# A change to a kernel

A Trainium2 kernel in raw Bass. Each change is traced through the code before it is run; then its result is given, and at the end why.

## The inputs

The reference program's inputs, by name, type and shape:

~~~text
x: float32 [2, 2048, 512]
ctx_1024: float32 [2, 77, 512]
cond_1024: float32 [2, 512]
L0_xcond_Wq: float32 [512, 512]
L0_xcond_bq: float32 [512]
L0_xcond_Wkv: float32 [512, 1024]
L0_xcond_bkv: float32 [1024]
L0_xcond_Wp: float32 [512, 512]
L0_xcond_bp: float32 [512]
L0_xcond_Wss_q: float32 [512, 1024]
L0_xcond_bss_q: float32 [1024]
L0_xcond_Wss_kv: float32 [512, 1024]
L0_xcond_bss_kv: float32 [1024]
L1_xcond_ada_w: float32 [512, 3072]
L1_xcond_ada_b: float32 [3072]
L1_xcond_qkv_w: float32 [512, 1536]
L1_xcond_qkv_b: float32 [1536]
L1_xcond_self_o_w: float32 [512, 512]
L1_xcond_self_o_b: float32 [512]
L1_xcond_norm2_g: float32 [512]
L1_xcond_norm2_b: float32 [512]
L1_xcond_q_w: float32 [512, 512]
L1_xcond_q_b: float32 [512]
L1_xcond_kv_w: float32 [512, 1024]
L1_xcond_kv_b: float32 [1024]
L1_xcond_cross_o_w: float32 [512, 512]
L1_xcond_cross_o_b: float32 [512]
L1_xcond_mlp_w1: float32 [512, 2048]
L1_xcond_mlp_b1: float32 [2048]
L1_xcond_mlp_w2: float32 [2048, 512]
L1_xcond_mlp_b2: float32 [512]
~~~

## The kernel

This version passes the check below. Parts that the changes do not touch are left out, as marked.

~~~python
from contextlib import ExitStack
import numpy as np
import concourse.bass as bass
from concourse import mybir
F32 = mybir.dt.float32
F32R = mybir.dt.float32r
ALU = mybir.AluOpType
ACT = mybir.ActivationFunctionType
AX = mybir.AxisListType
P = 128
B, T, C = 2, 2048, 512
S = 77
HEADS, DH = 16, 32
HID = 4 * C
KT = C // P
HT = HID // P
W = 512
CHUNKS = T // W
TT = W // P
GH = P // DH
GROUPS = HEADS // GH
SCALE = DH ** -0.5
PARTS = [(0, 0), (0, 1), (1, 0)]
DMA = 16
MODS = (2 + 2 + 6 + 1) * KT
def channels(ap):
    return ap.rearrange("(t p) n -> p t n", p=P)
def column(ap):
    return ap.rearrange("(t p) -> p t", p=P)
def chunk_after(i, b):
    return (i, 1) if b == 0 else (i + 1, 0)
def conditioning(nc, d, mod, gates, kv):
    NS, NA = 2 * C // P, 6 * C // P
    with nc.cleanup_on_exit(), ExitStack() as ctx:
        sb = lambda n, s, t=F32: ctx.enter_context(nc.sbuf_tensor("cn_" + n, s, t))
        sem = lambda n: nc.alloc_semaphore("cn_" + n)
        ps = ctx.enter_context(nc.psum_tensor("cn_ps", [P, 8, W], F32))
# ... lines 38 to 68 left out
        SMALL = 15
        @block.sync
        def _(sp):
            with nc.allow_non_contiguous_dma(reason="short vectors, once"):
# ... lines 73 to 76 left out
                for o, n, name in ((0, NS, "L0_xcond_bss_q"), (NS, NS, "L0_xcond_bss_kv"), (2 * NS, NA, "L1_xcond_ada_b")):
                    sp.dma_start(bias[:, o:o + n], column(d[name])).then_inc(small_in, DMA)
                for a, name in enumerate(("L0_xcond_bkv", "L1_xcond_kv_b")):
                    sp.dma_start(kbias[:, a], column(d[name][0:C])).then_inc(small_in, DMA)
                    sp.dma_start(vbias[:, a], d[name][C:2 * C].partition_broadcast(S)).then_inc(small_in, DMA)
# ... lines 82 to 84 left out
                sp.dma_start(mod[:, 2 * NS + NA:2 * NS + NA + KT, 1], column(d["L1_xcond_norm2_b"])).then_inc(small_in, DMA)
            for a, name in enumerate(("L0_xcond_Wss_q", "L0_xcond_Wss_kv")):
                sp.dma_start(wss[:, a], channels(d[name])).then_inc(wss_in, DMA)
            for a, name in enumerate(("L0_xcond_Wkv", "L1_xcond_kv_w")):
                sp.dma_start(wkv[:, a], channels(d[name])).then_inc(wkv_in, DMA)
            sp.dma_start(ada[:], channels(d["L1_xcond_ada_w"])).then_inc(ada_in, DMA)
            sp.wait_ge(split, 2)
            sp.wait_ge(v_out, 2 * B)
            for a in range(2):
                for b in range(B):
                    for part, t in ((0, khi), (1, klo)):
                        sp.dma_start(kv[a][0][part, b].rearrange("(t p) s -> p t s", p=P), t[:, a, b].bitcast(F32)).then_inc(stored, DMA)
                    sp.dma_start(kv[a][1][b], vf[:, a, b]).then_inc(stored, DMA)
            sp.wait_ge(g_out, 2 * B)
# ... lines 99 to 102 left out
        def _(pe):
# ... lines 104 to 120 left out
            pe.wait_ge(wkv_in, DMA * 2)
            for n, a in enumerate((1, 0)):
                pe.wait_ge(ctx_out, 1 if a == 1 else 1 + B)
                for b in range(B):
# ... lines 125 to 155 left out
        def _(act):
# ... lines 157 to 160 left out
            act.activation(rstd[:], mv[:, :, 1], ACT.Sqrt, bias=epst[:, 0:1]).then_inc(sqrt_done, 1)
            for n, a in enumerate((1, 0)):
                for b in range(B):
                    act.wait_ge(k_done, n * B + b + 1)
# ... lines 165 to 169 left out
        def _(dve):
# ... lines 171 to 202 left out
            for b in range(B):
# ... lines 204 to 206 left out
                ins.then_inc(ctx_out, 1)
            for n, a in enumerate((1, 0)):
                for b in range(B):
                    dve.wait_ge(v_done, n * B + b + 1)
# ... lines 211 to 227 left out
def chunk_pass(nc, d, name, x_in, x_out, o_in, w_out, b_out, gate, eps, scale, shift, projections, values, plain=None):
    NM = sum(KT for _ in projections)
    TILES = NM + (TT if values else 0)
    RING = 4
    OS = 2 if plain is not None else 1
    XC = 2 if gate is None else 0
    with nc.cleanup_on_exit(), ExitStack() as ctx:
        sb = lambda n, s, t=F32: ctx.enter_context(nc.sbuf_tensor(f"{name}_{n}", s, t))
        sem = lambda n: nc.alloc_semaphore(f"{name}_{n}")
        po = ctx.enter_context(nc.psum_tensor(name + "_po", [P, 2, W], F32))
        pt = ctx.enter_context(nc.psum_tensor(name + "_pt", [P, 2, W], F32))
        pp = ctx.enter_context(nc.psum_tensor(name + "_pp", [P, RING, W], F32))
        ident = sb("ident", [P, P])
        weights = ([w_out] if o_in is not None else []) + [w for w, _, _ in projections] + ([values[0]] if values else [])
        NWT = len(weights)
# ... lines 243 to 282 left out
        if o_in is not None:
            small.append((orow[:], b_out.partition_broadcast(P)))
        if gate is not None:
            small += [(grow[:, b], gate[b].partition_broadcast(P)) for b in range(B)]
        if values:
            small.append((vrow[:], values[1].partition_broadcast(P)))
        m = 0
        for _, bias, _ in projections:
            small.append((pbias[:, m:m + KT], column(bias)))
            m += KT
        N = CHUNKS * B
# ... lines 294 to 298 left out
            def load_weight(k):
                if k >= 2:
                    sp.wait_ge(w_lo, k - 1)
                sp.dma_start(stage[:, k % 2], channels(weights[k])).then_inc(stage_in[k % 2], DMA)
            def load_x(i, b, first=False):
                if not first:
                    sp.wait_ge(xn_done, (2 * (i - 1) + b + 1) * TT)
                    if x_out is not None:
                        sp.sem_inc(passed, 1)
                        sp.wait_ge(x_stored[b], DMA * i)
                    sp.sem_inc(passed, 1)
                sp.dma_start(x[:, b], x_in[b, bass.ds(i * W, W), :].rearrange("(t p) c -> p t c", p=P)).then_inc(x_in_s[b], DMA)
            def load_o(i, b):
                sp.wait_ge(o_lo, 2 * i + b + 1)
                sp.sem_inc(passed, 1)
                sp.dma_start(o[:], o_in[b, :, bass.ds(i * W, W)].rearrange("(t p) w -> p t w", p=P)).then_inc(o_loaded, DMA)
            def store_x(i, b):
                sp.wait_ge(x_ready, (2 * i + b + 1) * TT + XC)
                sp.sem_inc(passed, 1)
                sp.dma_start(x_out[b, bass.ds(i * W, W), :].rearrange("(t p) c -> p t c", p=P), x[:, b]).then_inc(x_stored[b], DMA)
# ... lines 319 to 333 left out
            def superstep(i, b, left):
                if left > 2:
                    if o_in is not None and plain is None:
                        load_o(i + 1, b)
                    load_x(i + 1, b)
                if left > 1 and x_out is not None:
                    store_x(*chunk_after(i, b))
                if plain is not None and left > 3:
                    load_o(*chunk_after(i + 1, b))
                store_outputs(i, b)
# ... lines 344 to 375 left out
        def _(pe):
            def split_matmul(out_ap, lhs, rhs):
                for t in range(KT):
                    for q, (pm, pw) in enumerate(PARTS):
                        mm = pe.matmul(out_ap, lhs(pw, t), rhs(pm, t), start=(t == 0 and q == 0),
                                       stop=(t == KT - 1 and q == 2))
                return mm
            def output_projection(i, b):
                n = 2 * i + b
                pe.wait_ge(o_lo, n + 2)
                for tt in range(TT):
                    pe.wait_ge(x_ready, n * TT + tt + 1) if gate is None else pe.wait_ge(gated_done, n * TT + tt + 1)
                    split_matmul(po[:, tt % 2], lambda s, t: os_[:, b % OS, s, t, tt * P:(tt + 1) * P],
                                 lambda s, t: wparts[:, 0, s, t]).then_inc(oproj_done, 1)
            def turn(i, b):
                n = 2 * i + b
                for t in range(KT):
                    pe.wait_ge(u_done, n * KT + t + 1)
                    for tt in range(TT):
                        if t == 0:
                            pe.wait_ge(xn_done, n * TT + tt + 1)
                        mm = pe.transpose(pt[:, t % 2, tt * P:(tt + 1) * P], xn[:, tt, t * P:(t + 1) * P], ident[:])
                    mm.then_inc(turned, 1)
            def project(i, b):
                n = 2 * i + b
                pe.wait_ge(u_lo, n + 2)
                for t in range(TILES):
                    pe.wait_ge(proj_out, n * TILES + t + 1)
                    w = NWT - len(projections) - (1 if values else 0) + t // KT
                    if t < NM:
                        mm = split_matmul(pp[:, t % RING], lambda s, k: wparts[:, w, s, k, t % KT * P:(t % KT + 1) * P],
# ... lines 407 to 411 left out
            def superstep(i, b, left):
                if left > 1 and o_in is not None:
                    output_projection(*chunk_after(i, b))
                if plain is not None:
                    turn(i, b)
                if left > 1 and o_in is None:
                    turn(*chunk_after(i, b))
                if TILES:
                    project(i, b)
                if left > 1 and o_in is not None and plain is None:
                    turn(*chunk_after(i, b))
            pe.wait_ge(small_in, DMA * len(small))
            if NWT:
                pe.wait_ge(w_lo, NWT if o_in is None else 1)
# ... lines 426 to 437 left out
        def _(act):
            def split_o(i, b):
                n = 2 * i + b
                act.wait_ge(o_loaded, DMA * (n + 1))
                if not isinstance(n, int) or n >= OS:
                    act.wait_ge(x_ready if gate is None else gated_done, (n - OS + 1) * TT + 2)
                act.activation(os_[:, b % OS, 0], o[:], ACT.Copy).then_inc(o_hi, 1)
            def std(i, b):
                act.wait_ge(var_done, 2 * i + b + 1)
                act.activation(rstd[:], mv[:, :, 1], ACT.Sqrt, bias=epst[:, 0:1]).then_inc(std_done, 1)
            def modulate(i, b):
                n = 2 * i + b
                for t in range(KT):
                    act.wait_ge(turned, n * KT + t + 1)
                    if t == 0:
                        act.wait_ge(u_lo, n + 1)
                        if plain is not None:
                            act.wait_ge(u_stored[b], 2 * DMA * (i + 1))
                    act.activation(us[:, b, 0, t], pt[:, t % 2], ACT.Identity, bias=shift(b, t), scale=scale(b, t))
                    act.activation(u[:, t], pt[:, t % 2], ACT.Identity, bias=shift(b, t), scale=scale(b, t)).then_inc(u_done, 1)
            def evacuate(i, b):
                n = 2 * i + b
                for t in range(NM):
                    act.wait_ge(proj_done, n * TILES + t + 1)
                    act.wait_ge(out_stored[t % RING], DMA * (n * (NM // RING) + t // RING + 1))
                    act.activation(out[:, t % RING, 0], pp[:, t % RING], ACT.Identity, bias=pbias[:, t:t + 1]).then_inc(proj_hi, 1)
# ... lines 464 to 492 left out
                std(0, 1)
            with act.Fori(0, CHUNKS - 1) as i:
                for b in range(B):
                    superstep(i, b, 3)
            for b in range(B):
                superstep(CHUNKS - 1, b, B - b)
        @block.vector
        def _(dve):
            def split_o(i, b):
                n = 2 * i + b
                dve.wait_ge(o_hi, n + 1)
                dve.tensor_tensor(os_[:, b % OS, 1], o[:], os_[:, b % OS, 0].bitcast(F32), ALU.subtract).then_inc(o_lo, 1)
            def normalise(i, b, first=False):
                n = 2 * i + b
                dve.wait_ge(x_in_s[b], DMA * (i + 1))
                for tt in range(TT):
                    if o_in is not None:
                        dve.wait_ge(oproj_done, n * TT + tt + 1)
                        dve.wait_ge(biased, n + 1)
                        if gate is not None:
                            dve.tensor_tensor(gated[:, tt % 2], po[:, tt % 2], grow[:, b], ALU.mult).then_inc(gated_done, 1)
                            dve.wait_ge(gated_done, n * TT + tt + 3)
                            dve.tensor_tensor(x[:, b, tt], x[:, b, tt], gated[:, tt % 2], ALU.add).then_inc(x_ready, 1)
                            dve.wait_ge(x_ready, n * TT + tt + 1)
                        else:
                            dve.tensor_tensor(x[:, b, tt], po[:, tt % 2], x[:, b, tt], ALU.add).then_inc(x_ready, 1)
                            dve.wait_ge(x_ready, n * TT + tt + 3)
                    dve.bn_stats(stats[:, tt], x[:, b, tt]).then_inc(stats_done, 1)
                dve.wait_ge(stats_done, (n + 1) * TT)
                dve.sem_inc(aggregating, 1)
                for tt in range(TT):
                    ins = dve.bn_aggr(mv[:, tt], stats[:, tt])
                ins.then_inc(var_done, 1)
                dve.wait_ge(std_done, n + 1)
                dve.reciprocal(rstd[:], rstd[:]).then_inc(rstd_done, 1)
                dve.wait_ge(rstd_done, n + 1)
                if not first:
                    dve.wait_ge(turned, n * KT)
                for tt in range(TT):
                    dve.tensor_scalar(xn[:, tt], x[:, b, tt], mv[:, tt, 0:1], rstd[:, tt:tt + 1],
                                      ALU.subtract, ALU.mult).then_inc(xn_done, 1)
            def evacuate(i, b):
                n = 2 * i + b
                for t in range(NM):
                    dve.wait_ge(proj_hi, n * NM + t + 1)
                    dve.scalar_tensor_tensor(out=out[:, t % RING, 1], in0=pp[:, t % RING], scalar=pbias[:, t:t + 1],
                                             in1=out[:, t % RING, 0].bitcast(F32), op0=ALU.add, op1=ALU.subtract).then_inc(proj_out, 1)
                for t in range(NM, TILES):
                    dve.wait_ge(proj_done, n * TILES + t + 1)
                    dve.wait_ge(v_stored[t % 2], DMA * (n * (TT // 2) + (t - NM) // 2 + 1))
                    dve.tensor_tensor(vout[:, t % 2], pp[:, t % RING], vrow[:], ALU.add).then_inc(proj_out, 1)
            def split_u(i, b):
                n = 2 * i + b
                for t in range(KT):
                    dve.wait_ge(u_done, n * KT + t + 3)
                    ins = dve.tensor_tensor(us[:, b, 1, t], u[:, t], us[:, b, 0, t].bitcast(F32), ALU.subtract)
                ins.then_inc(u_lo, 1)
            def superstep(i, b, left):
                if plain is not None and left > 2:
                    split_o(i + 1, b)
                if o_in is None and left > 1:
                    split_u(*chunk_after(i, b))
                if o_in is not None and left > 1:
                    normalise(*chunk_after(i, b))
                    if plain is None and left > 2:
                        split_o(i + 1, b)
                if o_in is None and left > 2:
                    normalise(i + 1, b)
                evacuate(i, b)
                if plain is not None:
                    split_u(i, b)
                if o_in is not None and plain is None and left > 1:
                    split_u(*chunk_after(i, b))
            dve.memset(epst[:], eps).then_inc(rows_ready, 1)
            dve.sem_inc(proj_out, RING)
            dve.sem_inc(u_lo, 1)
            if o_in is not None:
                dve.sem_inc(o_lo, 1)
                dve.sem_inc(gated_done if gate is not None else x_ready, 2)
                split_o(0, 0)
            for k in range(NWT):
                dve.wait_ge(w_hi, k + 1)
                dve.tensor_tensor(wparts[:, k, 1], stage[:, k % 2], wparts[:, k, 0].bitcast(F32), ALU.subtract).then_inc(w_lo, 1)
            normalise(0, 0, True)
            if plain is None:
                split_u(0, 0)
            if o_in is not None:
                split_o(0, 1)
            else:
                normalise(0, 1)
            with dve.Fori(0, CHUNKS - 1) as i:
                for b in range(B):
                    superstep(i, b, 3)
            for b in range(B):
                superstep(CHUNKS - 1, b, B - b)
        if o_in is not None:
            @block.gpsimd
            def _(pool):
                pool.wait_ge(small_in, DMA * len(small))
                if gate is not None:
                    for b in range(B):
                        ins = pool.tensor_tensor(brow[:, b], orow[:], grow[:, b], ALU.mult)
                    ins.then_inc(rows_done, 1)
                    pool.wait_ge(rows_done, 1)
                def add_bias(i, b):
                    row = orow[:] if gate is None else brow[:, b]
                    pool.wait_ge(x_in_s[b], DMA * (i + 1))
                    pool.tensor_tensor(x[:, b], x[:, b], row.unsqueeze(1).to_broadcast([P, TT, C]), ALU.add).then_inc(biased, 1)
                with pool.Fori(0, CHUNKS) as i:
                    for b in range(B):
                        add_bias(i, b)
def attention(nc, d, name, q_in, k_in, v_in, o_out, keys):
    NKT = -(-keys // P)
    KR = keys // NKT
    KC = -(-keys // W)
    KW = keys // KC
    KE = KW + KW % 2
    if KC > 1:
        UNITS = [(h, [qt], kc) for h in range(GH) for qt in range(TT) for kc in range(KC)]
    else:
        UNITS = [(h, list(range(TT)), 0) for h in range(GH)]
    U = len(UNITS)
    QR = 4
    ER = 4
    POOLED = [t for t in range(NKT - 2) if t % 3 != 2] if NKT > 2 else []
    ADDS = max(len(POOLED) - 1, 0)
    STEPS = B * GROUPS * CHUNKS
    BODY = 2 * CHUNKS
    TURN_KT = max(NKT - 3, 0)
    TURN = GH * (TURN_KT + 1)
    HEAD = 14 if NKT > 1 else U
    TILES = GH * NKT + 1
    RING = 3
    LATE = 1 if NKT > 1 else 2
    DIVIDE_AT = range(6, 14, 2) if NKT > 1 else range(4)
    SETUP = 3 + KW % 2
    with nc.cleanup_on_exit(), ExitStack() as ctx:
        sb = lambda n, s, t=F32: ctx.enter_context(nc.sbuf_tensor(f"{name}_{n}", s, t))
        sem = lambda n: nc.alloc_semaphore(f"{name}_{n}")
        sm = ctx.enter_context(nc.psum_tensor(name + "_sm", [P, RING, W], F32))
        st = ctx.enter_context(nc.psum_tensor(name + "_st", [P, RING, W], F32))
        acc = ctx.enter_context(nc.psum_tensor(name + "_acc", [P, 2, W], F32))
        ident = sb("ident", [P, P])
        mask = sb("mask", [P, GH])
        ones = sb("ones", [P, DH])
        q = sb("q", [P, QR, GH, W], F32R)
        k = sb("k", [P, 2, GH, KC * KE], F32R)
        v = sb("v", [P, 2, NKT, P])
        e = sb("e", [P, ER, GH, W])
        if POOLED:
            esum = sb("esum", [P, GH, W])
        peak = sb("peak", [P, U])
        top = sb("top", [P, GH * TT])
        neg_hi = sb("neg_hi", [P, GH * TT], F32R)
        neg = sb("neg", [P, TT, P])
        rows = sb("rows", [P, 2, W])
        sums = sb("sums", [P, 2, 2, W])
        den_t = sb("den_t", [P, W])
        inv = sb("inv", [P, W // DH])
        inv_b = sb("inv_b", [P, W])
        inv_t = sb("inv_t", [P, 2, W])
        o = sb("o", [P, 2, W])
        small_in, set_up, pool_set_up = sem("small_in"), sem("set_up"), sem("pool_set_up")
        q_loaded = [sem(f"q_loaded{r}") for r in range(QR)]
        rows_ready = [sem(f"rows_ready{r}") for r in range(QR)]
        k_loaded, v_loaded = [sem("k_loaded0"), sem("k_loaded1")], [sem("v_loaded0"), sem("v_loaded1")]
        unit_done, unit_read = sem("unit_done"), sem("unit_read")
        top_done, neg_done, neg_ready = sem("top_done"), sem("neg_done"), sem("neg_ready")
        score_done, score_read, tile_used, e_added = sem("score_done"), sem("score_read"), sem("tile_used"), sem("e_added")
        divided, acc_read, scaled = sem("divided"), sem("acc_read"), sem("scaled")
        o_stored = [sem("o_stored0"), sem("o_stored1")]
        passed = sem("passed")
        block = ctx.enter_context(nc.Block())
        def exists(i, j):
            return not isinstance(i, int) or 0 <= BODY * i + j < STEPS
        def place(kt, h):
            return GH * kt + h + (GH * kt + h >= TURN)
        def number(i, j, p):
            return (BODY * i + j) * TILES + p + (p < TURN or exists(i, j + 1))
        def turned(i, j):
            return number(i, j - 1, TURN) if j else 0
        def bank_free(engine, i, j, p):
            near = p < 2 or (TURN < p <= TURN + RING and not exists(i, j + 1))
            engine.wait_ge(score_read, number(i, j, p) + near)
        def bank_of_unit(j, u):
            return (j % BODY + u) % RING
        def units_of_step(i, j):
            units = [(j + 1, u) for u in range(HEAD, U)] + [(j + 2, u) for u in range(HEAD)]
            return [(m, u) for m, u in units if exists(i, m)]
        def run(engine, step, first, late):
            for j in range(first):
                step(0, j)
            with engine.Fori(0, STEPS // BODY - 1) as i:
                for j in range(first, BODY + first):
                    step(i, j)
            for j in range(first, BODY + late):
                step(STEPS // BODY - 1, j)
        @block.sync
        def _(sp):
            for dst, src in ((ident[:], d["ident"]), (mask[:], d["mask"])):
                sp.dma_start(dst, src).then_inc(small_in, DMA)
            for s in o_stored:
                sp.sem_inc(s, DMA)
            def load_q(i, j):
                for row, part in enumerate((0, 0, 1)):
                    src = q_in[part].rearrange("b (g h r) t -> (b g) r h t", g=GROUPS, h=GH)
                    sp.dma_start(q[row * DH:(row + 1) * DH, j % QR].bitcast(F32),
                                 src[2 * i + j // CHUNKS, :, :, j % CHUNKS * W:(j % CHUNKS + 1) * W]
                                 ).then_inc(q_loaded[j % QR], DMA)
            def load_k(i, g):
                for row, part in enumerate((0, 1, 0)):
                    src = k_in[part].rearrange("b (g h r) t -> (b g) r h t", g=GROUPS, h=GH)
                    sp.dma_start(k[row * DH:(row + 1) * DH, g % 2, :, 0:keys].bitcast(F32),
                                 src[2 * i + g]).then_inc(k_loaded[g % 2], DMA)
            def load_v(i, g):
                sp.dma_start(v[0:KR, g % 2], v_in[(i + g // 2) // 2, :, bass.ds(((i + g // 2) % 2 * 2 + g % 2) * P, P)].rearrange("(t p) c -> p t c", p=KR)
                             ).then_inc(v_loaded[g % 2], DMA)
            def spread_rows(i, j):
                sp.wait_ge(score_read, turned(i, j) + 3)
                sp.dma_start(q[3 * DH:P, j % QR].bitcast(F32), rows[3 * DH:P, j % 2].unsqueeze(1).to_broadcast([DH, GH, W])
                             ).then_inc(rows_ready[j % QR], DMA)
            def store_o(i, j):
                sp.wait_ge(scaled, BODY * i + j + 3)
                sp.sem_inc(passed, 1)
                dst = o_out.rearrange("b (g p) t -> (b g) p t", p=P)
                sp.dma_start(dst[2 * i + j // CHUNKS, :, j % CHUNKS * W:(j % CHUNKS + 1) * W],
                             o[:, j % 2]).then_inc(o_stored[j % 2], DMA)
            def step(i, j):
                if exists(i, j - 1) and exists(i, j + QR - 1):
                    sp.wait_ge(score_done, (BODY * i + j) * TILES + 1)
                    sp.sem_inc(passed, 1)
                if exists(i, j + QR - 1):
                    load_q(i, j + QR - 1)
                if j % CHUNKS == 0 and exists(i, j + CHUNKS):
                    load_k(i, j // CHUNKS + 1)
                    if exists(i, j - 1):
                        sp.wait_ge(tile_used, (BODY * i + j) * NKT + ER)
                        sp.sem_inc(passed, 1)
                    load_v(i, j // CHUNKS + 1)
                if exists(i, j - LATE - 1):
                    store_o(i, j - LATE - 1)
                if exists(i, j + 1):
                    spread_rows(i, j + 1)
            load_q(0, 0)
            load_k(0, 0)
            load_v(0, 0)
            for j in range(1, QR - 1):
                load_q(0, j)
            spread_rows(0, 0)
            run(sp, step, LATE + 1, LATE + 1)
            for s in o_stored:
                sp.wait_ge(s, DMA * (STEPS // 2 + 1))
        @block.tensor
        def _(pe):
            def score_unit(i, j, u):
                n, g = BODY * i + j, j // CHUNKS
                h, tiles, kc = UNITS[u]
                if u == 0:
                    pe.wait_ge(q_loaded[j % QR], 3 * DMA * (BODY // QR * i + j // QR + 1))
                    if j % CHUNKS == 0:
                        pe.wait_ge(k_loaded[g % 2], 3 * DMA * (i + g // 2 + 1))
                pe.wait_ge(unit_read, n * U + u + (j % BODY == 0 and u < 2))
                for x, qt in enumerate(tiles):
                    mm = pe.matmul(sm[:, bank_of_unit(j, u), x * KE:(x + 1) * KE], q[0:3 * DH, j % QR, h, qt * P:(qt + 1) * P],
                                   k[0:3 * DH, g % 2, h, kc * KE:(kc + 1) * KE], start=True, stop=True)
                mm.then_inc(unit_done, 1)
            def turn_peaks(i, j):
                pe.wait_ge(neg_ready, 2 * (BODY * i + j + 1))
                if j:
                    bank_free(pe, i, j - 1, TURN)
                for qt in range(TT):
                    mm = pe.transpose(st[:, TURN % RING if j else 0, qt * P:(qt + 1) * P], neg[:, qt], ident[:])
                mm.then_inc(score_done, 1)
            def score_tile(i, j, kt, h):
                g = j // CHUNKS
                if kt == 0 and h == 0:
                    pe.wait_ge(rows_ready[j % QR], DMA * (BODY // QR * i + j // QR + 1))
                    if j % CHUNKS == 0:
                        pe.wait_ge(pool_set_up, 1)
                bank_free(pe, i, j, place(kt, h))
                pe.matmul(st[0:KR, place(kt, h) % RING], k[:, g % 2, h, kt * P:kt * P + KR],
                          q[:, j % QR, h], start=True, stop=True).then_inc(score_done, 1)
            def weigh(i, j, kt):
                n, g = BODY * i + j, j // CHUNKS
                if kt == 0:
                    pe.wait_ge(acc_read, n + 1)
                    if j % CHUNKS == 0:
                        pe.wait_ge(v_loaded[g % 2], DMA * (i + g // 2 + 1))
                pe.wait_ge(score_read, number(i, j, place(kt, GH - 1)) + 3)
                for h in range(GH):
                    rows = slice(h * DH, (h + 1) * DH)
                    mm = pe.matmul(acc[rows, 0], v[0:KR, g % 2, kt, rows], e[0:KR, (j * NKT + kt) % ER, h],
                                   start=(kt == 0), stop=(kt == NKT - 1), tile_position=(0, h * DH))
                if kt in POOLED:
                    mm.then_inc(tile_used, 1)
            def add_up(i, j, kt):
                if kt in POOLED:
                    return
                first = min(t for t in range(NKT) if t not in POOLED)
                operands = [e[0:KR, (j * NKT + kt) % ER]]
                if POOLED and kt == NKT - 1:
                    pe.wait_ge(e_added, (BODY * i + j + 1) * ADDS)
                    operands.append(esum)
                for x, operand in enumerate(operands):
                    for h in range(GH):
                        mm = pe.matmul(acc[h * DH:(h + 1) * DH, 1], ones[0:KR], operand[:, h], start=(kt == first),
                                       stop=(kt == NKT - 1 and x == len(operands) - 1), tile_position=(0, h * DH))
                mm.then_inc(tile_used, 1)
            def step(i, j):
                turn = exists(i, j + 1)
                total = NKT * 8 + (NKT - len(POOLED) + (NKT > 1)) * 4
                units = units_of_step(i, j)
                given, weight = 0, 0
                for kt in range(NKT):
                    parts = [(1, score_tile, (i, j, kt, h)) for h in range(GH)] if exists(i, j) else []
                    w = (i, j, kt - 1) if kt else (i, j - 1, NKT - 1)
                    if exists(w[0], w[1]) and (kt == 0 or exists(i, j)):
                        products = [(4, weigh, w), ((w[2] not in POOLED) * (4 + 4 * (w[2] == NKT - 1 > 0)), add_up, w)]
                        parts = parts[:2] + products[:1] + parts[2:] + products[1:] if NKT > 1 else products + parts
                    if kt == TURN_KT and turn:
                        parts.append((0, turn_peaks, (i, j + 1)))
                    for part_weight, part, where in parts:
                        part(*where)
                        weight += part_weight
                        while given < len(units) and given * total <= (weight - 1) * U:
                            score_unit(i, *units[given])
                            given += 1
                for m, u in units[given:]:
                    score_unit(i, m, u)
            pe.sem_inc(tile_used, ER)
            pe.wait_ge(small_in, 2 * DMA)
            pe.wait_ge(set_up, SETUP)
            for u in range(U):
                score_unit(0, 0, u)
            turn_peaks(0, 0)
            for u in range(HEAD):
                score_unit(0, 1, u)
            run(pe, step, LATE, 1)
        @block.scalar
        def _(act):
            def take_rows(i, j):
                if exists(i, j - 2):
                    act.wait_ge(rows_ready[(j - 2) % QR], DMA * (BODY // QR * i + (j - 2) // QR + 1))
                act.wait_ge(score_done, turned(i, j) + 1)
                act.activation(rows[3 * DH:P, j % 2], st[3 * DH:P, TURN % RING if j else 0], ACT.Copy).then_inc(score_read, 1)
            def exponentials(i, j, kt):
                n = BODY * i + j
                act.wait_ge(tile_used, n * NKT + kt + 1)
                before = (kt - ER) % NKT
                if before in POOLED and (kt >= ER or exists(i, j - 1)):
                    act.wait_ge(e_added, (n - (kt < ER)) * ADDS + max(POOLED.index(before), 1))
                for h in range(GH):
                    act.wait_ge(score_done, number(i, j, place(kt, h)) + 1)
                    act.activation(e[0:KR, (j * NKT + kt) % ER, h], st[0:KR, place(kt, h) % RING], ACT.Exp,
                                   scale=SCALE).then_inc(score_read, 1)
            def fetch_sums(i, j):
                n = BODY * i + j
                act.wait_ge(tile_used, (n + 1) * NKT + ER)
                act.wait_ge(scaled, n + 1)
                act.activation(sums[:, j % 2], acc[:], ACT.Copy).then_inc(acc_read, 1)
            def step(i, j):
                if NKT == 1 and exists(i, j - 1):
                    fetch_sums(i, j - 1)
                for kt in range(NKT):
                    if exists(i, j):
                        exponentials(i, j, kt)
                    if NKT > 1 and kt == 0 and exists(i, j - 1):
                        fetch_sums(i, j - 1)
                    if kt == TURN_KT and exists(i, j + 1):
                        take_rows(i, j + 1)
            act.sem_inc(score_read, 2)
            act.sem_inc(acc_read, 1)
            act.wait_ge(set_up, SETUP)
            take_rows(0, 0)
            run(act, step, LATE, 1)
        @block.vector
        def _(dve):
            def peak_of_unit(i, j, u):
                h, tiles, _ = UNITS[u]
                if u == 0 and exists(i, j - 1):
                    dve.wait_ge(neg_ready, 2 * (BODY * i + j))
                dve.wait_ge(unit_done, (BODY * i + j) * U + u + 1)
                src = sm[:, bank_of_unit(j, u), 0:len(tiles) * KE].rearrange("p (x k) -> p x k", k=KE)[:, :, 0:KW]
                dst = peak[:, u:u + 1] if KC > 1 else top[:, h * TT:(h + 1) * TT]
                dve.tensor_reduce(dst, src, AX.X, ALU.max).then_inc(unit_read, 1)
            def minus_peaks(i, j):
                n = BODY * i + j
                dve.wait_ge(unit_read, (n + 1) * U + 2)
                if KC > 1:
                    dve.tensor_reduce(top[:], peak[:].rearrange("p (x c) -> p x c", c=KC), AX.X, ALU.max).then_inc(top_done, 1)
                    dve.wait_ge(top_done, n + 1)
                dve.tensor_scalar(neg_hi[:], top[:], -1.0, None, ALU.mult).then_inc(neg_done, 1)
                dve.wait_ge(neg_done, n + 1)
                if exists(i, j - 1):
                    dve.wait_ge(score_done, turned(i, j - 1) + 1)
                by_head = lambda ap: ap.rearrange("p (h t) -> p h t", t=TT)
                parts = neg[:, :, 3 * DH:3 * DH + 2 * GH].rearrange("p t (h s) -> p h t s", s=2)
                dve.tensor_copy(parts[:, :, :, 0], by_head(neg_hi[:].bitcast(F32))).then_inc(neg_ready, 1)
                dve.scalar_tensor_tensor(out=parts[:, :, :, 1], in0=by_head(top[:]), scalar=-1.0, in1=by_head(neg_hi[:].bitcast(F32)),
                                         op0=ALU.mult, op1=ALU.subtract).then_inc(neg_ready, 1)
            def divide(i, j, part):
                n = BODY * i + j
                if part == 0:
                    dve.wait_ge(acc_read, n + 2)
                    ins = dve.transpose(den_t[:], sums[:, j % 2, 1])
                else:
                    dve.wait_ge(divided, 4 * n + part)
                if part == 1:
                    ins = dve.reciprocal(inv[:], den_t[:].rearrange("p (c r) -> p c r", r=DH)[:, :, 0])
                if part == 2:
                    ins = dve.tensor_copy(inv_b[:].rearrange("p (c r) -> p c r", r=DH), inv[:].unsqueeze(2).to_broadcast([P, W // DH, DH]))
                if part == 3:
                    dve.wait_ge(scaled, n + 1)
                    ins = dve.transpose(inv_t[:, j % 2], inv_b[:])
                ins.then_inc(divided, 1)
            def step(i, j):
                units = units_of_step(i, j)
                for x in range(U):
                    if x < len(units):
                        m, u = units[x]
                        peak_of_unit(i, m, u)
                        if u == U - 1:
                            minus_peaks(i, m)
                    if x in DIVIDE_AT and exists(i, j - LATE):
                        divide(i, j - LATE, DIVIDE_AT.index(x))
            dve.sem_inc(unit_read, 2)
            dve.memset(ones[:], 1.0).then_inc(set_up, 1)
            dve.memset(neg[:], 0.0).then_inc(set_up, 1)
            if KE > KW:
                dve.memset(k[0:3 * DH, :, :, keys:].bitcast(F32), 0.0).then_inc(set_up, 1)
            dve.wait_ge(small_in, 2 * DMA)
            dve.tensor_copy(k[3 * DH:P, 0], mask[3 * DH:P].unsqueeze(2).to_broadcast([DH, GH, KC * KE])).then_inc(set_up, 1)
            dve.wait_ge(set_up, SETUP)
            for m, u in [(0, u) for u in range(U)] + [(1, u) for u in range(HEAD)]:
                peak_of_unit(0, m, u)
                if u == U - 1:
                    minus_peaks(0, m)
            run(dve, step, LATE, LATE)
        @block.gpsimd
        def _(pool):
            def add(i, j, x):
                n, slot = BODY * i + j, lambda x: (j * NKT + POOLED[x]) % ER
                pool.wait_ge(score_read, number(i, j, place(POOLED[x], GH - 1)) + 3)
                if x > 1:
                    pool.wait_ge(e_added, n * ADDS + x - 1)
                elif exists(i, j - 1):
                    pool.wait_ge(tile_used, n * NKT + ER)
                pool.tensor_tensor(esum[:], e[:, slot(0)] if x == 1 else esum[:], e[:, slot(x)], ALU.add).then_inc(e_added, 1)
            def scale(i, j):
                n = BODY * i + j
                pool.wait_ge(o_stored[j % 2], DMA * (BODY // 2 * i + j // 2 + 1))
                pool.wait_ge(divided, 4 * (n + 1))
                pool.tensor_tensor(o[:, j % 2], sums[:, j % 2, 0], inv_t[:, j % 2], ALU.mult).then_inc(scaled, 1)
            def step(i, j):
                if POOLED and exists(i, j):
                    for x in range(1, 3):
                        add(i, j, x)
                if exists(i, j - LATE):
                    scale(i, j - LATE)
                if POOLED and exists(i, j):
                    for x in range(3, len(POOLED)):
                        add(i, j, x)
            pool.sem_inc(scaled, 2)
            pool.wait_ge(small_in, 2 * DMA)
            pool.tensor_copy(k[3 * DH:P, 1], mask[3 * DH:P].unsqueeze(2).to_broadcast([DH, GH, KC * KE])).then_inc(pool_set_up, 1)
            run(pool, step, LATE, LATE)
def mlp(nc, d, u_in, x_in, gate, out):
    with nc.cleanup_on_exit(), ExitStack() as ctx:
        sb = lambda n, s, t=F32: ctx.enter_context(nc.sbuf_tensor("mlp_" + n, s, t))
        sem = lambda n: nc.alloc_semaphore("mlp_" + n)
        ph = ctx.enter_context(nc.psum_tensor("mlp_ph", [P, 4, W], F32))
        py = ctx.enter_context(nc.psum_tensor("mlp_py", [P, TT, W], F32))
# ... lines 965 to 984 left out
        NP = len(pieces)
        SMALL = 1 + 2 * B
        @block.sync
        def _(sp):
# ... lines 989 to 991 left out
            for b in range(B):
                sp.dma_start(brow[:, b], d["L1_xcond_mlp_b2"].partition_broadcast(P)).then_inc(small_in, DMA)
                sp.dma_start(grow[:, b], gate[b].partition_broadcast(P)).then_inc(small_in, DMA)
            for k, (src, _) in enumerate(pieces):
                if k >= 2:
                    sp.wait_ge(w_lo, k - 1)
                sp.dma_start(stages[k % 2], src).then_inc(stage_in[k % 2], DMA)
            def load_u(i, b, first=False):
                if not first:
                    sp.wait_ge(used, (2 * i + b - 1) * HT + 2)
                    sp.sem_inc(passed, 1)
                for part in range(2):
                    sp.dma_start(us[:, b, part].bitcast(F32), u_in[part, b, :, bass.ds(i * W, W)].rearrange("(t p) w -> p t w", p=P)).then_inc(u_loaded[b], DMA)
            def chunk(i, b, left):
                sp.wait_ge(stored, DMA * (2 * i + b + 1))
                sp.sem_inc(passed, 1)
                sp.dma_start(x[:], x_in[b, bass.ds(i * W, W), :].rearrange("(t p) c -> p t c", p=P)).then_inc(x_loaded, DMA)
                if left > 1:
                    load_u(*chunk_after(i, b))
                sp.wait_ge(x_ready, (2 * i + b + 1) * TT)
                sp.sem_inc(passed, 1)
                sp.dma_start(out[b, bass.ds(i * W, W), :].rearrange("(t p) c -> p t c", p=P), x[:]).then_inc(stored, DMA)
# ... lines 1014 to 1022 left out
        def _(pe):
            def hidden(i, b, m):
                n = 2 * i + b
                if m == 0:
                    pe.wait_ge(u_loaded[b], 2 * DMA * (i + 1))
                pe.wait_ge(gelu_done, n * HT + m + 1)
                for t in range(KT):
                    for s, (pm, pw) in enumerate(PARTS):
                        mm = pe.matmul(ph[:, m % 4], w1[:, pw, t, m * P:(m + 1) * P], us[:, b, pm, t],
                                       start=(t == 0 and s == 0), stop=(t == KT - 1 and s == 2))
                mm.then_inc(hidden_done, 1)
            def output(i, b, m):
                n = 2 * i + b
                if m == 0:
                    pe.wait_ge(y_read, n * TT + 1)
                pe.wait_ge(g_lo, n * HT + m + 1)
                for tt in range(TT):
                    for s, (pm, pw) in enumerate(PARTS):
                        mm = pe.matmul(py[:, tt], gs[:, m % 2, pw, tt * P:(tt + 1) * P], w2[:, pm, m],
                                       start=(m == 0 and s == 0), stop=(m == HT - 1 and s == 2))
                mm.then_inc(used, 1)
# ... lines 1044 to 1053 left out
        def _(act):
            act.sem_inc(gelu_done, 4)
            for k, (_, dst) in enumerate(pieces):
                act.wait_ge(stage_in[k % 2], DMA * (k // 2 + 1))
                act.activation(dst[:, 0], stages[k % 2], ACT.Copy).then_inc(w_hi, 1)
# ... lines 1059 to 1068 left out
        def _(dve):
            dve.sem_inc(y_read, 1)
            for k, (_, dst) in enumerate(pieces):
                dve.wait_ge(w_hi, k + 1)
                dve.tensor_tensor(dst[:, 1], stages[k % 2], dst[:, 0].bitcast(F32), ALU.subtract).then_inc(w_lo, 1)
# ... lines 1074 to 1090 left out
        def _(pool):
            pool.wait_ge(small_in, DMA * SMALL)
            pool.tensor_tensor(brow[:], brow[:], grow[:], ALU.mult).then_inc(rows_done, 1)
            pool.wait_ge(rows_done, 1)
            with pool.Fori(0, CHUNKS) as i:
                for b in range(B):
                    pool.wait_ge(x_loaded, DMA * (2 * i + b + 1))
                    pool.tensor_tensor(x[:], x[:], brow[:, b].unsqueeze(1).to_broadcast([P, TT, C]), ALU.add).then_inc(biased, 1)
def build(nc, d, out):
    def dram(name, shape, t=F32):
        return nc.dram_tensor("s_" + name, shape, t, kind="Internal").ap()
# ... lines 1102 to 1107 left out
    with nc.sbuf_tensor("mod", [P, MODS, B], F32) as mod:
        def vector_of(tile):
            return lambda b, t: mod[:, tile + t, b:b + 1]
        w = lambda name, c: d[name][:, c * C:(c + 1) * C]
        vec = lambda name, c: d[name][c * C:(c + 1) * C]
# ... lines 1113 to 1127 left out
def kernel(**inputs):
# ... lines 1129 to 1132 left out
    arrays["in_ident"] = np.eye(P, dtype=np.float32)
    arrays["in_mask"] = np.zeros((P, GH), np.float32)
    for h in range(GH):
        arrays["in_mask"][3 * DH + 2 * h:3 * DH + 2 * h + 2, h] = 1.0
    d = {k[3:]: nc.dram_tensor(k, a.shape, mybir.dt.from_np(a.dtype), kind="ExternalInput").ap() for k, a in arrays.items()}
    out = nc.dram_tensor("out", (B, T, C), F32, kind="ExternalOutput").ap()
    build(nc, d, out)
    r = run_bass_kernel_spmd(nc, [arrays], core_ids=[0])
    return r.results[0]["out"]
~~~

## The check

Each version is built for the chip and then run in the instruction-level simulator with its race detector on. The run must end, and the outputs must be finite and agree with the reference within bounds. A version can fail by a data race, a semaphore race, a deadlock, NaN or inf, wrong values, a read of memory that it has not written, or a refusal by the build. The simulator fills memory that was never written with NaN and refuses most reads of bytes that still belong to an earlier tile.

## Change 1, to the kernel above

~~~diff
--- before.py
+++ after.py
@@ -620,6 +620,8 @@
     BODY = 2 * CHUNKS
     TURN_KT = max(NKT - 3, 0)
     TURN = GH * (TURN_KT + 1)
+    GROUP = 2 if NKT > 1 else 1
+    AT_ONCE = 3 if NKT > 1 else 4
     HEAD = 14 if NKT > 1 else U
     TILES = GH * NKT + 1
     RING = 3
@@ -772,32 +774,32 @@
                 bank_free(pe, i, j, place(kt, h))
                 pe.matmul(st[0:KR, place(kt, h) % RING], k[:, g % 2, h, kt * P:kt * P + KR],
                           q[:, j % QR, h], start=True, stop=True).then_inc(score_done, 1)
-            def weigh(i, j, kt):
+            def weigh(i, j, tiles):
                 n, g = BODY * i + j, j // CHUNKS
-                if kt == 0:
+                if tiles[0] == 0:
                     pe.wait_ge(acc_read, n + 1)
                     if j % CHUNKS == 0:
                         pe.wait_ge(v_loaded[g % 2], DMA * (i + g // 2 + 1))
-                pe.wait_ge(score_read, number(i, j, place(kt, GH - 1)) + 3)
-                for h in range(GH):
-                    rows = slice(h * DH, (h + 1) * DH)
-                    mm = pe.matmul(acc[rows, 0], v[0:KR, g % 2, kt, rows], e[0:KR, (j * NKT + kt) % ER, h],
-                                   start=(kt == 0), stop=(kt == NKT - 1), tile_position=(0, h * DH))
-                if kt in POOLED:
-                    mm.then_inc(tile_used, 1)
-            def add_up(i, j, kt):
-                if kt in POOLED:
-                    return
+                for kt in tiles:
+                    pe.wait_ge(score_read, number(i, j, place(kt, GH - 1)) + 3)
+                    for h in range(GH):
+                        rows = slice(h * DH, (h + 1) * DH)
+                        mm = pe.matmul(acc[rows, 0], v[0:KR, g % 2, kt, rows], e[0:KR, (j * NKT + kt) % ER, h],
+                                       start=(kt == 0), stop=(kt == NKT - 1), tile_position=(0, h * DH))
+                if all(kt in POOLED for kt in tiles):
+                    mm.then_inc(tile_used, len(tiles))
+            def add_up(i, j, tiles):
                 first = min(t for t in range(NKT) if t not in POOLED)
-                operands = [e[0:KR, (j * NKT + kt) % ER]]
-                if POOLED and kt == NKT - 1:
+                operands = [(kt, e[0:KR, (j * NKT + kt) % ER]) for kt in tiles if kt not in POOLED]
+                if POOLED and NKT - 1 in tiles:
                     pe.wait_ge(e_added, (BODY * i + j + 1) * ADDS)
-                    operands.append(esum)
-                for x, operand in enumerate(operands):
+                    operands.append((NKT, esum))
+                for kt, operand in operands:
                     for h in range(GH):
                         mm = pe.matmul(acc[h * DH:(h + 1) * DH, 1], ones[0:KR], operand[:, h], start=(kt == first),
-                                       stop=(kt == NKT - 1 and x == len(operands) - 1), tile_position=(0, h * DH))
-                mm.then_inc(tile_used, 1)
+                                       stop=(kt == NKT - (not POOLED)), tile_position=(0, h * DH))
+                if operands:
+                    mm.then_inc(tile_used, len(tiles))
             def step(i, j):
                 turn = exists(i, j + 1)
                 total = NKT * 8 + (NKT - len(POOLED) + (NKT > 1)) * 4
@@ -805,18 +807,24 @@
                 given, weight = 0, 0
                 for kt in range(NKT):
                     parts = [(1, score_tile, (i, j, kt, h)) for h in range(GH)] if exists(i, j) else []
-                    w = (i, j, kt - 1) if kt else (i, j - 1, NKT - 1)
-                    if exists(w[0], w[1]) and (kt == 0 or exists(i, j)):
-                        products = [(4, weigh, w), ((w[2] not in POOLED) * (4 + 4 * (w[2] == NKT - 1 > 0)), add_up, w)]
+                    w = (i, j, kt) if kt else (i, j - 1, NKT)
+                    if exists(w[0], w[1]) and (kt == 0 or exists(i, j)) and kt % GROUP == 0:
+                        tiles = list(range(w[2] - GROUP, w[2]))
+                        sums = sum(t not in POOLED for t in tiles) + (w[2] == NKT > 1)
+                        products = [(4 * GROUP, weigh, (w[0], w[1], tiles)), (4 * sums, add_up, (w[0], w[1], tiles))]
                         parts = parts[:2] + products[:1] + parts[2:] + products[1:] if NKT > 1 else products + parts
                     if kt == TURN_KT and turn:
                         parts.append((0, turn_peaks, (i, j + 1)))
                     for part_weight, part, where in parts:
+                        while part == turn_peaks and given < len(units) and units[given][0] == j + 1:
+                            score_unit(i, *units[given])
+                            given += 1
                         part(*where)
                         weight += part_weight
-                        while given < len(units) and given * total <= (weight - 1) * U:
-                            score_unit(i, *units[given])
-                            given += 1
+                        for _ in range(AT_ONCE):
+                            if given < len(units) and given * total <= (weight - 1) * U:
+                                score_unit(i, *units[given])
+                                given += 1
                 for m, u in units[given:]:
                     score_unit(i, m, u)
             pe.sem_inc(tile_used, ER)
~~~

### Trace

1. The diff, in order.
- Constants: `GROUP = 2 if NKT > 1 else 1` and `AT_ONCE = 3 if NKT > 1 else 4`. No buffer is added.
- `weigh(i, j, tiles)`: several key tiles per call. It touches `acc[:, 0]`, `v`, `e`, `score_read`, `acc_read`, `v_loaded` and `tile_used`, now incremented by `len(tiles)`.
- `add_up(i, j, tiles)`: touches `acc[:, 1]`, `ones`, `e`, `esum`, `e_added` and `tile_used`, with new start/stop conditions.
- `step`: products only where `kt % GROUP == 0`, new weights, a loop that issues units before `turn_peaks`, and at most `AT_ONCE` units after each part. It touches `sm`, `unit_done` and `unit_read`.

2. Shapes for the long case, 2048 keys: NKT=16, KC=4, U=64, TURN_KT=13, TURN=56. POOLED = 0,1,3,4,6,7,9,10,12,13, ADDS=9. Tiles 2,5,8,11,14,15 are not pooled. With 77 keys: NKT=1, U=4, HEAD=4, POOLED empty.

3. Is every tile covered once? At kt=0, `w = (i, j - 1, 16)` gives tiles [14,15] of the previous step. At kt=2 the pair is [0,1], and at kt=14 it is [12,13]. Odd kt has no product. That is eight pairs per step. In the tail, j=8 on the last trip, `exists(i, j)` is false, so only kt=0 runs, with [14,15] of j=7. In step 0, `exists(0, -1)` is false and nothing runs at kt=0. Coverage is complete.

4. Does `tile_used` rise by two exactly once per pair? Pairs (0,1), (6,7) and (12,13) are all pooled: `weigh` increments by 2, `add_up` has no operands and `if operands:` skips it. The other five contain a non-pooled tile: `weigh` skips and `add_up` increments by 2. The total is 16, as before. The increment sits on the pair's last matmul, and the Trainium skill (TensorE) says matmuls complete in program order, so it covers every earlier read of the pair.

5. Is an increment of 2 on a matmul legal? The overview of the Trainium skill lists compute semaphores as incremented by 1. Printed code passes counts through the same argument (`then_inc(..., DMA)` on transfers, and `sem_inc(tile_used, ER)`), but no printed compute instruction uses a count other than 1. Whether the builder takes it is not shown; this remains a small risk of refusal.

6. Are accumulation flags right? In `weigh`, start is at tile 0 and stop at 15. In `add_up`, `first` = 2 and start occurs only there; stop is `kt == NKT - (not POOLED)` = 16, the number given to `esum`. With one tile it is 1-1=0, which is tile 0 with both flags. `acc[:, 0]` and `acc[:, 1]` are different banks, so one start does not clear the other's bits, and each head occupies its own quadrant.

7. Can `e` be overwritten early? Exp of kt waits `tile_used, n * NKT + kt + 1`; less the preset 4, that means tile kt-4 is counted. At kt=4, n=0, the wait is 5; pair (0,1) makes it 6. At kt=6 the wait is 7; pair (2,3) makes it 8, after its sums. Counts only arrive later than the reads they cover. GpSimd's reads are still guarded by `e_added`: exp 7 follows tile 3 and needs add x=2. No overwrite.

8. Does waiting for whole pairs close a cycle with four slots? Exp 4 and 5 need pair (0,1), issued in kt=2 after two score tiles; of the exps, that `weigh` waits for none later than exp 1. Exp 6 and 7 need (2,3), issued in kt=4, which waits for exp 3. Pair (4,5) at kt=6 needs exp 5, which, of the pairs of its step, needs only (0,1). At the seam, exp 0 and 1 of the next step need tiles 12 and 13, counted in kt=14, where `weigh` waits for exp 13. Exp 2 needs (14,15), issued at the next kt=0 after exp 15, which itself needs (10,11). Each dependency lies behind.

9. `score_read` in `weigh`: `number(i, j, place(kt, GH - 1)) + 3` with place(13,3)=55, before the turn at 56, and place(14,3)=60 after it. Each tile in the pair waits for its own exps, so `e` is written before it is read.

10. `acc`: pair (0,1) waits `acc_read, n + 1`, that is, the fetch of step n-1. The fetch waits `(n + 1) * NKT + ER`, reached by pair (14,15) including `esum`. Pool's x=1 add waits `n * NKT + ER`, so it cannot overwrite `esum` early; `add_up` waits all nine adds. `load_v` uses the same whole-step count.

11. Can unit pacing stall VectorE before the fetch? VectorE stops after its unit x=6 in `divide` part 0, having read 7 units, so PE may issue through x=9 without the divide. Weights at kt=0 run 1, 2, 10, 11, 12, then `add_up` 24. `given * 156 <= (weight - 1) * 64` gives 1, 1, 4, 5, 5 units before `add_up`. Five is below ten, and score tiles 0 to 3 are already issued for exp 0, so the fetch follows. No cycle.

12. Exp 8 needs add x=3, which GpSimd runs after `scale(j - 1)`, which needs `divide` at x=12. PE therefore must issue 13 units before it depends on exp 8. After `add_up` 8 units are out; four score tiles in kt=1 reach weight 28, 27*64/156 = 11.07, so 12 units; the kt=2 `weigh` passes 13. Well ahead.

13. `turn_peaks(i, j + 1)` needs all units of j+1, the first 50 in `units`. The cap could lag; `while part == turn_peaks and given < len(units) and units[given][0] == j + 1` issues the rest first. VectorE's `minus_peaks` waits for the earlier `turn_peaks(j)`, already past. Step 0, with fewer products, is closed by the same loop. Leftovers go out in `for m, u in units[given:]`, in the old order.

14. The short case: GROUP=1, tiles=[0], sums=1, `w[2] == NKT > 1` false, weights 4 and 4 as before. A cap of 4 equals U, so it never binds, and units belong to j+2, so the new loop is idle. The local `sums` hides the SBUF tensor only inside PE's `step`, which does not read it.

15. Weighing. No race, cycle, or wrong flag appears in the printed lines. The riskiest access is Exp writing an `e` slot of a pair counted by one increment; `act.wait_ge(tile_used, n * NKT + kt + 1)` with the increment on the pair's last matmul closes it. The residue is the increment of 2. The forecast is a pass.

Verdict before the run: it passes the check (chance of passing: 85 in 100).

### Result

The version passed the check.

## Why change 1 passed

A near version deadlocked:

~~~text
DeadlockException: Deadlock detected!
simulate(): machine quiescent with 9 timeline(s) still parked — deadlock:
  Core 0: PE waits for DVE, DVE waits for PE.
  The program has branches, so an instruction said to be still to come may never run.
  Core 0: PE is stuck at I-7060 (EventSemaphore, just before kernel.py:766): a2_neg_ready (Sem119) is 2 and must be >= 4. DVE I-19143 (TensorCopy, kernel.py:895) would add 1, but comes 4 instructions after I-19136, where DVE is stuck; 29 more instructions would add to it.
[cut]
~~~

From that version to this one:

~~~diff
--- before.py
+++ after.py
@@ -817,4 +817,7 @@
                         parts.append((0, turn_peaks, (i, j + 1)))
                     for part_weight, part, where in parts:
+                        while part == turn_peaks and given < len(units) and units[given][0] == j + 1:
+                            score_unit(i, *units[given])
+                            given += 1
                         part(*where)
                         weight += part_weight
~~~

The easiest place to break is `turn_peaks(0, 1)` in step 0. Its `pe.wait_ge(neg_ready, 2 * (BODY * i + j + 1))` asks for 4. VectorE's `minus_peaks` reaches that value only after all 50 remaining units of j=1 (u=14 to 63) have been read, and PE itself must issue those units first.

Pacing alone falls one short. Before `turn_peaks` at kt=13, step 0 has 56 score weights, 48 from six `weigh` pairs and 16 from `add_up`: 120. The test `given * total <= (weight - 1) * U` then allows 7616/156 = 48.8, so at most 49 units, even without `AT_ONCE`. The old one-tile schedule also had tile 12's `weigh` by then: 124, hence 51 units. A middle step adds 20 from the previous step's last pair, so 140 allows 58.

The near version lacks the `while part == turn_peaks` loop. Its message matches: PE stuck with `a2_neg_ready` at 2 and needing 4, DVE waiting for PE a few instructions before the TensorCopy. That DVE waits for the last unit is likely; its semaphore is not printed. The loop issues every outstanding unit of j+1 before PE waits. The deciding rule comes from the code: PE cannot issue a unit behind its own unmet wait.

The trace in hindsight. Step 13 decided it: it quotes the guarding loop and notes that step 0 has fewer products. Step 13 is incomplete, though: it offers "The cap could lag" without counting step 0, where pacing permits only 49 of 50 units whatever the cap, because pairing delays tile 12's weight past kt=13. The other recounts hold: 1, 1, 4, 5, 5 units before `add_up`, 8 after it, 12 after kt=1.

The pass settles step 5's doubt for the builder and simulator: a compute increment of 2 is accepted there. On a chip it was not run. No step rested on left-out lines.

To carry over. When work is regrouped in a schedule that paces one engine's issues by accumulated weight, recount at each wait in the first step, where the previous step's work is missing, whether everything that wait depends on has already been issued.
